# A change to a kernel

A Trainium2 kernel in raw Bass. Each change is traced through the code before it is run; then its result is given, and at the end why.

## The inputs

The reference program's inputs, by name, type and shape:

~~~text
L0_attn_x: float32 [4, 1024, 128]
L0_attn_Wq: float32 [128, 128]
L0_attn_bq: float32 [128]
L0_attn_Wk: float32 [128, 128]
L0_attn_bk: float32 [128]
L0_attn_Wv: float32 [128, 128]
L0_attn_bv: float32 [128]
L0_attn_Wo: float32 [128, 128]
L0_attn_bo: float32 [128]
L0_attn_rel_key: float32 [256, 8]
L0_ffn_w1_w: float32 [512, 128]
L0_ffn_w1_s: float32 [512]
L0_ffn_w2_w: float32 [512, 128]
L0_ffn_w2_s: float32 [512]
L0_ffn_h1_w: float32 [512, 512]
L0_ffn_h1_s: float32 [512]
L0_ffn_h2_w: float32 [512, 512]
L0_ffn_h2_s: float32 [512]
L0_ffn_w3_w: float32 [128, 512]
L0_ffn_w3_s: float32 [128]
~~~

## The kernel

This version passes the check below. Parts that the changes do not touch are left out, as marked.

~~~python
import concourse.bass as bass
from concourse import mybir
from contextlib import ExitStack
F32 = mybir.dt.float32
F32R = mybir.dt.float32r
BF16 = mybir.dt.bfloat16
ALU = mybir.AluOpType
ACT = mybir.ActivationFunctionType
AX = mybir.AxisListType
B, S, E = 4, 1024, 128
HD, H = 8, 16
P = 256
HID = 512
TOK = B * S
BLK = 128
NB = S // BLK
# ... lines 17 to 21 left out
EPS = 1e-5
# ... lines 23 to 42 left out
EVENB = 8 * EVENW + 2
# ... lines 44 to 48 left out
NU = B * H // UH
HPS = HG // 2
STEPS = 2 * NG * HPS
ESTEPS = 2 * EVEN * HPS
SETS = 2 * NG
QB = UH * NB
RCH = SCOLS // QB
FILL = BLK // RCH
MCH = 2
MASKS = FILL // MCH
BG = H // HG
DROW = B * H * S
FC = 512
NC = S // FC
# ... lines 63 to 68 stand in the diff
    return bass.AP(handle, offset, dims)
def wait_alone(eng, sem, value, passed):
    eng.wait_ge(sem, value)
    eng.sem_inc(passed, 1)
def turns(eng, n, body):
# ... lines 74 to 79 stand in the diff
        build(nc, ctx, x, Wq, bq, Wk, bk, Wv, bv, Wo, bo, rel, w1, s1, w2, s2, h1, sh1, h2, sh2, w3, s3, out)
def build(nc, ctx, x, Wq, bq, Wk, bk, Wv, bv, Wo, bo, rel, w1, s1, w2, s2, h1, sh1, h2, sh2, w3, s3, out):
    def sb(name, shape, dt=F32, where=ctx):
        return where.enter_context(nc.sbuf_tensor(name, shape, dt))
    def ps(name, shape, where=ctx):
        return where.enter_context(nc.psum_tensor(name, shape, F32))
    def sem(name):
        return ctx.enter_context(nc.semaphore(name))
# ... lines 88 to 94 left out
    ident = sb("ident", [128, 128])
    rel_w = sb("rel_w", [KROWS, P + BLK], BF16)
    vo_all = sb("vo_all", [128, UNITS * NB * 32])
    wo_sb = sb("wo_sb", [128, 128])
    bo_b = sb("bo_b", [128, 128])
# ... lines 100 to 114 stand in the diff
    one = ExitStack()
# ... lines 116 to 133 left out
    mv = sb("mv", [128, NB, 2], F32, one)
# ... lines 135 to 190 left out
    sp = nc.sync
# ... lines 192 to 198 left out
        at = (u * 2 + hg) * (HG * S)
# ... lines 200 to 208 left out
    with nc.Block() as block:
        @block.sync
        def _(sp):
            def tokens(b):
                sp.dma_start(x_all[:, b * S:(b + 1) * S].rearrange("p (t e) -> p t e", e=E),
                             ap(x.tensor, b * (S * E), [[E, 128], [128 * E, NB], [1, E]])).then_inc(s_xin, 16)
# ... lines 215 to 405 left out
            def root(b):
                act.wait_ge(s_ln, b * LNS + 3)
                nc.scalar.activation(std[:, :], var_e[:, :], ACT.Sqrt).then_inc(s_std, 1)
# ... lines 409 to 460 left out
        def _(pe):
# ... lines 462 to 513 left out
            nc.tensor.matmul(p_tr[0:1, 0:128], gap_any[:, :], ident[:, :], start=True, stop=True).then_inc(s_gsum, 1)
    pone.close()
# ... lines 516 to 526 stand in the diff
    t_alone = sem("t_alone")
    t_s = sem("t_s")
    t_add = sem("t_add")
    t_exp = sem("t_exp")
    t_pv = sem("t_pv")
    t_rel = sem("t_rel")
# ... lines 533 to 537 left out
    t_acc = sem("t_acc")
# ... lines 539 to 546 stand in the diff
    KEEP_AT = {13: 0, 23: 1}
    SUM_AT = {31: 0, STEPS + 3: 1}
# ... lines 549 to 554 stand in the diff
        hg, k = divmod(k, per)
        return odd * EVEN + k // HPS, hg, k % HPS
    def set_of(m):
        g, hg, _ = step(m * HPS)
        return g, hg
    def entries(u):
# ... lines 561 to 570 stand in the diff
    for at, entry in enumerate(order):
        SLOT_OF[entry] = at % SLOTS
# ... lines 573 to 579 stand in the diff
        CD[kind, c] = at + 1 - CA[kind, c]
    REL = {e: at + 1 for at, e in enumerate(fills)}
    def freed(eng, entry):
        before = BEFORE[entry]
        if before is None:
            return
# ... lines 586 to 591 stand in the diff
            eng.wait_ge(t_cd, CD[before])
    def filled(eng, entry):
        eng.wait_ge(t_cd, CD[entry])
        eng.wait_ge(t_ca, CA[entry])
    def fill_views(kind, c, slot):
        r = (c % FILL) * RCH
        got = p_s[slot][:, :].rearrange("p (r h i) -> p h i r", h=UH, i=NB)
# ... lines 599 to 601 left out
        got = p_s[slot][:, :].rearrange("p (r q) -> p q r", q=QB)
        return ap(even_b, NEAR[0] * BLK + r, [[EVENB * BLK, 128], [2 * BLK, QB], [1, RCH]]), got
    with nc.Block() as block:
        @block.sync
# ... lines 606 to 613 stand in the diff
                     for d, v in ((s1_c, s1), (s2_c, s2), (sh1_c, sh1), (sh2_c, sh2))]:
                sp.dma_start(dst, src).then_inc(a_small, 16)
            for u in range(1, NU):
                for half in range(2):
                    sp.wait_ge(t_rel, REL["odd", (u - 1) * FILL + (half + 1) * (FILL // 2) - 1])
                    load_rows(u, half)
                for hg in range(2):
# ... lines 621 to 626 stand in the diff
                r = m * MCH * RCH
                filled(pool, ("even", u * FILL + (m + 1) * MCH - 1))
                blocks = [[EVENB * BLK, 128], [2 * BLK, QB], [1, MCH * RCH]]
# ... lines 630 to 637 left out
            def widen(u, hg):
                if u > 0:
                    pool.wait_ge(t_pv, u * SETS - (1 - hg) * (NG - EVEN))
                at = (u * 2 + hg) * (NB * 32)
                nc.gpsimd.tensor_copy(v_sb[hg][:, :, :].rearrange("p n (h d) -> p n h d", h=HG)[:, :, :, 0:HD],
                                      vo_all[:, at:at + NB * 32].rearrange("p (n h d) -> p n h d", n=NB, h=HG)).then_inc(t_v, 1)
            for u in range(NU):
                for m in range(MASKS):
# ... lines 646 to 651 stand in the diff
                g, hg, hp = step(k)
                entry = ("scores", u * STEPS + k)
# ... lines 654 to 711 left out
            def outputs(u, hg):
                pe.wait_ge(t_acc, u * 2 + hg + 1)
                for n in range(NB):
                    at = (n % 2) * TCOLS + (n // 2) * BLK
                    last = nc.tensor.transpose(p_o[:, n * BLK:(n + 1) * BLK], o_acc[:, hg, at:at + BLK], ident[:, :])
                last.then_inc(t_otr, 1)
            def late(u, k):
                if k in PV_AT:
# ... lines 720 to 739 stand in the diff
                return ap(even_b, (h * EVENW + pos) * BLK, [[EVENB * BLK, 128], [EVENW * BLK, 2]] + dims)
# ... lines 741 to 771 left out
            def copy_fill(kind, c):
                entry = (kind, c)
                u = c // FILL
                if by_act(kind, c):
                    return
                if u > 0:
                    dve.wait_ge(t_add, u * STEPS if kind == "odd" else (u - 1) * STEPS + ESTEPS)
                dve.wait_ge(t_rel, REL[entry])
                to, got = fill_views(kind, c, SLOT_OF[entry])
                nc.vector.tensor_copy(to, got).then_inc(t_cd, 1)
# ... lines 782 to 785 left out
            def normalise(u, hg):
# ... lines 787 to 792 left out
                nc.vector.tensor_tensor(dst.rearrange("p (q d) -> p q d", d=HD), o_t[:, :, 0:HD],
                                        o_rcp[:, :].unsqueeze(2).broadcast_to([128, HG * NB, HD]),
                                        ALU.mult).then_inc(t_o, 1)
            def late(u, k):
                if k in SUM_AT:
# ... lines 798 to 803 stand in the diff
                for k in range(STEPS):
                    if u > 0:
# ... lines 806 to 817 stand in the diff
                n = u * STEPS + k
# ... lines 819 to 824 left out
            def copy_fill(kind, c):
                entry = (kind, c)
                u = c // FILL
                if not by_act(kind, c):
                    return
                if u > 0:
                    act.wait_ge(t_add, u * STEPS if kind == "odd" else (u - 1) * STEPS + ESTEPS)
                act.wait_ge(t_rel, REL[entry])
                to, got = fill_views(kind, c, SLOT_OF[entry])
                nc.scalar.activation(to, got, ACT.Copy).then_inc(t_ca, 1)
            def keep(u, hg):
                act.wait_ge(t_pv, u * SETS + (hg + 1) * EVEN)
# ... lines 837 to 842 stand in the diff
                for k in range(STEPS):
# ... lines 844 to 858 stand in the diff
    q_h = got.enter_context(nc.sbuf_tensor("q_h", [ROWS, S], BF16))
    k_h = got.enter_context(nc.sbuf_tensor("k_h", [ROWS, S], BF16))
# ... lines 861 to 882 left out
    with nc.Block() as block:
# ... lines 884 to 934 left out
        def _(dve):
# ... lines 936 to 965 left out
            with dve.If(taken(dve)):
# ... lines 967 to 1023 stand in the diff
# ... lines 1024 to 1026 left out
    def layers(n):
        got = [(n, 1, 0), (n, 1, 1), (n, 2, 0), (n, 2, 1)]
# ... lines 1029 to 1034 left out
    Z = {t: i + 1 for i, t in enumerate(TILES)}
# ... lines 1036 to 1046 left out
        at = Z[tile] - 1 - NZ
        if at < 0:
            return
        before = TILES[at]
        if before in GHI:
            eng.wait_ge(f_ghi, GHI[before])
        elif before in OUTS:
            eng.wait_ge(w_zT, OUTS[before])
        elif before in GATED:
# ... lines 1056 to 1058 left out
    def bank(tile):
        return p_z[(Z[tile] - 1) % NZ]
# ... lines 1061 to 1100 stand in the diff
                    pool.wait_ge(f_mul, at)
                    if n > 0:
                        pool.wait_ge(f_z, Z[n - 1, 3, k, 4, 0])
                    nc.gpsimd.tensor_copy(hid_hi[k][0][:, o, :], act_f[k][:, o, :]).then_inc(f_hi, 1)
                    pool.wait_ge(f_hi, at)
# ... lines 1106 to 1112 stand in the diff
                if n + 2 < B:
                    gather(n + 2)
                if n + 1 < B:
                    add_x(n + 1)
                    for k in range(NC):
# ... lines 1118 to 1147 stand in the diff
                for k in range(NC):
                    pe.wait_ge(r_oT, n * NC + k + 1)
                    for t in range(NT):
                        c = (k * NT + t) * 128
                        last = nc.tensor.matmul(p_pre[k][:, t * 128:(t + 1) * 128], oT[:, c:c + 128], wo_sb[:, :],
                                                start=True, stop=True)
                    last.then_inc(r_y, 1)
            def pre_hidden(n):
                pe.wait_ge(r_dv, n * PRE + PRE)
                for k in range(NC):
                    transposes(p_pre[k], lambda t: y[:, t, :], k * NT).then_inc(r_xtr, 1)
# ... lines 1159 to 1186 left out
            def turn(n, low_parts):
# ... lines 1188 to 1201 left out
                    layer(n + 1, 0, 0, low_parts)
# ... lines 1203 to 1223 stand in the diff
            with pe.If(low < 1):
                for n in range(B):
                    turn(n, False)
# ... lines 1227 to 1242 stand in the diff
                for k in range(NC):
# ... lines 1244 to 1254 stand in the diff
                for k in range(NC):
                    act.wait_ge(r_xtr, n * NC + k + 1)
                    nc.scalar.activation(x1T_hi[:, k * FC:(k + 1) * FC], p_pre[k][:, :], ACT.Copy).then_inc(r_hi, 1)
            def silus(n, k):
                for tile in layer_tiles(n, 0, k):
                    o = tile[4]
                    if tile[3] == 1:
                        continue
# ... lines 1263 to 1270 stand in the diff
                for tile in layer_tiles(n, l, k):
# ... lines 1272 to 1280 left out
            def outputs(n, k):
                tile = (n, 3, k, 4, 0)
                if n > 0:
                    act.wait_ge(w_tr, (n - 1) * NC + k + 1)
# ... lines 1285 to 1307 stand in the diff
                if n + 1 < B:
                    pre_oT(n + 1)
# ... lines 1310 to 1326 left out
                    silus(n + 1, 1)
# ... lines 1328 to 1360 stand in the diff
                for k in range(NC):
                    dve.wait_ge(r_y, n * NC + k + 1)
# ... lines 1363 to 1376 stand in the diff
                    dve.wait_ge(r_hi, n * NC + k + 1)
                    nc.vector.tensor_tensor(x1T_lo[:, c], p_pre[k][:, :], x1T_hi[:, c].bitcast(F32),
# ... lines 1379 to 1394 stand in the diff
                for o in range(HC):
# ... lines 1396 to 1401 left out
            def splits(n, l, k):
                for o in range(HC):
                    tile = (n, l, k, l + 1, o)
# ... lines 1405 to 1434 stand in the diff
                    pre_y(n + 1)
# ... lines 1436 to 1449 left out
                if n + 1 < B:
                    gated(n + 1, 0)
# ... lines 1452 to 1457 stand in the diff
def kernel(**inputs):
# ... lines 1459 to 1464 left out
    for name in _INS:
        a = _np.ascontiguousarray(inputs[name])
        arrays[f"in_{name}_dram"] = a
        args.append(nc.dram_tensor(f"in_{name}_dram", a.shape, _mybir.dt.from_np(a.dtype), kind="ExternalInput").ap())
    args.append(nc.dram_tensor("out_dram", (B, S, E), _mybir.dt.float32, kind="ExternalOutput").ap())
# ... lines 1470 to 1472 left out
~~~

## The check

Each version is built for the chip and then run in the instruction-level simulator with its race detector on. The run must end, and the outputs must be finite and agree with the reference within bounds. A version can fail by a data race, a semaphore race, a deadlock, NaN or inf, wrong values, a read of memory that it has not written, or a refusal by the build. The simulator fills memory that was never written with NaN and refuses most reads of bytes that still belong to an earlier tile.

## Change 1, to the kernel above

~~~diff
--- before.py
+++ after.py
@@ -63,6 +63,9 @@
 NT = FC // 128
 NZ = 4
 HC = HID // 128
+PRE, POST = 12, 5
+class First:
+    pass
 def is_first(u):
     return isinstance(u, int) and u == 0
 def ap(handle, offset, dims):
@@ -74,6 +77,25 @@
     body(0, True)
     with eng.Fori(1, n) as i:
         body(i, False)
+def statistics(nc, dve, st, mv, rs, src, chain, at, alone):
+    for t in range(NB):
+        last = nc.vector.bn_stats(st[:, t, :], src(t))
+    last.then_inc(chain, 1)
+    wait_alone(dve, chain, at, alone)
+    for t in range(NB):
+        last = nc.vector.bn_aggr(mv[:, t, :], st[:, t, :])
+    last.then_inc(chain, 1)
+    dve.wait_ge(chain, at + 1)
+    nc.vector.tensor_scalar(rs[:, :], mv[:, :, 1], EPS, None, ALU.add).then_inc(chain, 1)
+def normalised(nc, dve, ffn, n, which, src):
+    at = n * PRE + 6 + 5 * which
+    dve.wait_ge(ffn.r_sd, n * 2 + which + 1)
+    nc.vector.reciprocal(ffn.rs[:, :], ffn.rs[:, :]).then_inc(ffn.r_dv, 1)
+    dve.wait_ge(ffn.r_dv, at)
+    for t in range(NB):
+        last = nc.vector.tensor_scalar(ffn.y[:, t, :], src[:, t, :], ffn.mv[:, t, 0:1], ffn.rs[:, t:t + 1],
+                                       ALU.subtract, ALU.mult)
+    last.then_inc(ffn.r_dv, 1)
 def attention_ffn(nc, x, Wq, bq, Wk, bk, Wv, bv, Wo, bo, rel, w1, s1, w2, s2, h1, sh1, h2, sh2, w3, s3, out):
     with ExitStack() as ctx:
         ctx.enter_context(nc.allow_non_contiguous_dma(reason="small parameters"))
@@ -100,15 +122,23 @@
     s1_c, s2_c, sh1_c, sh2_c = (sb(n, [128, HC]) for n in ("s1_c", "s2_c", "sh1_c", "sh2_c"))
     s3_c = sb("s3_c", [128, 1])
     WEIGHTS = [("w1", w1, HC, E), ("w2", w2, HC, E), ("h1", h1, HC, HID), ("h2", h2, HC, HID), ("w3", w3, 1, HID)]
-    EARLY = ()
-    wnat = [sb(f"{n}_nat", [128, rows, cols]) if w in EARLY else None for w, (n, _, rows, cols) in enumerate(WEIGHTS)]
     a_small = sem("a_small")
     a_wl = [sem(f"a_wl{n}") for n in range(len(WEIGHTS))]
     def load_weight(n):
-        nc.sync.dma_start(wnat[n][:, :, :], WEIGHTS[n][1].rearrange("(r p) c -> p r c", p=128)).then_inc(a_wl[n], 16)
+        nc.sync.dma_start(ffn.nat[n][:, :, :], WEIGHTS[n][1].rearrange("(r p) c -> p r c", p=128)).then_inc(a_wl[n], 16)
     far_flag = sb("far_flag", [1, 1], mybir.dt.int32)
     operands = ExitStack()
     q_sb = [sb(f"q_sb{p}", [KROWS, HG * S], BF16, operands) for p in range(2)]
+    ffn = First()
+    rows = ExitStack()
+    ffn.y = sb("y", [128, NB, 128], F32, rows)
+    ffn.oT = sb("oT", [128, S], F32, rows)
+    ffn.x1T_hi = sb("x1T_hi", [128, S], F32R, rows)
+    ffn.x1_first = sb("x1_first", [128, NB, 128], F32, rows)
+    rows.close()
+    sb("y_room", [128, NB, 128], F32, rows)
+    ffn.x1T_lo = sb("x1T_lo", [128, S], F32R, rows)
+    rows.close()
     q_rows = sb("q_rows", [ROWS, UH * S], BF16, operands)
     k_sb = [sb(f"k_sb{p}", [KROWS, HG * S], BF16, operands) for p in range(2)]
     v_sb = [sb(f"v_sb{p}", [128, NB, HG * 32], F32, operands) for p in range(2)]
@@ -516,11 +546,23 @@
     one.close()
     largest_scores(nc, sem, ident, rel_w, far_flag, q_sb, q_dram, k_dram, m_dram, r_dram)
     two = ExitStack()
+    even = ExitStack()
+    ffn.whi = [sb(f"{n}_hi", [128, cols // 128, rows * 128], F32R, even) for n, _, rows, cols in WEIGHTS]
+    ffn.wlo = [sb(f"{n}_lo", [128, cols // 128, rows * 128], F32R, even) for n, _, rows, cols in WEIGHTS]
+    ffn.nat = [sb(f"{n}_nat", [128, rows, cols], F32, even) for n, _, rows, cols in WEIGHTS[:-1]]
+    ffn.nat.append(ffn.nat[0][:, :, :].rearrange("p (r q) c -> p r (q c)", r=1))
+    ffn.low_max = sb("low_max", [128, len(WEIGHTS)], F32, even)
+    ffn.low_any = sb("low_any", [128, 1], F32, even)
+    ffn.low_flag = sb("low_flag", [1, 1], mybir.dt.int32, even)
+    even.close()
     even_b = sb("even_b", [128, EVENB * BLK], F32, two)
     odd_b = sb("odd_b", [128, UH * ODDW * BLK], F32, two)
     probs = [sb(f"probs{p}", [128, HG, TCOLS], F32, two) for p in range(PBUFS)]
     o_acc = sb("o_acc", [128, 2, S], F32, two)
     o_rcp = sb("o_rcp", [128, HG * NB], F32, two)
+    ffn.st = sb("st3", [128, NB, 6], F32, two)
+    ffn.mv = sb("mv3", [128, NB, 2], F32, two)
+    ffn.rs = sb("rs3", [128, NB], F32, two)
     ptwo = ExitStack()
     p_s = [ps(f"p_s{p}", [128, SCOLS], ptwo) for p in range(SLOTS)]
     p_o = ps("p_o", [128, S], ptwo)
@@ -539,8 +581,15 @@
     t_otr = sem("t_otr")
     t_rcp = sem("t_rcp")
     t_o = sem("t_o")
+    ffn.w, ffn.hi, ffn.lo = sem("a_w"), sem("a_whi"), sem("a_wlo")
+    ffn.lowa, ffn.low, ffn.sum = sem("a_lowa"), sem("a_low"), sem("a_sum")
+    ffn.alone = sem("a_alone")
+    ffn.r_x, ffn.r_otr, ffn.r_oT, ffn.r_y, ffn.r_dv = (sem(n) for n in ("r_x", "r_otr", "r_oT", "r_y", "r_dv"))
+    ffn.r_sd, ffn.r_x1, ffn.r_xtr, ffn.r_hi, ffn.r_lo = (sem(n) for n in ("r_sd", "r_x1", "r_xtr", "r_hi", "r_lo"))
+    ffn.r_oc = sem("r_oc")
     ODD_AT = {0: 0, 2: 1, 4: 2, 7: 3, 9: 4, 12: 5, 14: 6, 16: 7}
     EVEN_AT = {20: 0, 21: 1, 23: 2, 24: 3, 26: 4, 27: 5, 29: 6, 30: 7}
+    ODD_LAST = {0: 0, 1: 1, 2: 2, 4: 3, 5: 4, 6: 5, 8: 6, 9: 7}
     ACT_ODD = {1, 3, 5, 7}
     ACT_EVEN = {1, 4, 6}
     PV_AT = [6, 7, 8, 10, 12, 15, 16, 18, 20, 22, 25, 26, 28, 30, 34, 35, 36, 38]
@@ -549,6 +598,18 @@
     TURN_AT = {32: 0, STEPS + 4: 1}
     NORM_AT = {33: 0, STEPS + 5: 1}
     LATEST = STEPS + 5
+    OUTPUTS, PROJECT, HIDDEN = 0, 1, 5
+    FFN_AT = {11: OUTPUTS, 15: PROJECT, 24: 2, 25: 3, 26: 4, 28: HIDDEN, 29: 6, 30: 7, 32: 8}
+    PARTS_OF = {2: [(0, 0, 1), (1, 0, 1)], 3: [(2, 0, 2)], 4: [(2, 2, 2)], 6: [(3, 0, 2)], 7: [(3, 2, 2)], 8: [(4, 0, 4)]}
+    MADE = {i: sum(len(PARTS_OF[x]) for x in PARTS_OF if x <= i) for i in PARTS_OF}
+    LAST_OF = {w: MADE[max(i for i in PARTS_OF if PARTS_OF[i][-1][0] >= w and PARTS_OF[i][0][0] <= w)] for w in range(len(WEIGHTS))}
+    ROOT_AT = {18: 0, 24: 1}
+    SPLIT_AT = {25: 2, 26: 3, 27: 4, 29: HIDDEN, 30: 6, 31: 7, 33: 8}
+    LOW_AT = {33: (0, 1), 34: (2,), STEPS - 1: (3, 4)}
+    def odd_at(u, k):
+        return (ODD_LAST if u == NU - 1 else ODD_AT).get(k)
+    def ffn_at(u, k):
+        return FFN_AT.get(k) if u == NU - 1 else None
     def step(k):
         odd, k = (0, k) if k < ESTEPS else (1, k - ESTEPS)
         per = (NG - EVEN if odd else EVEN) * HPS
@@ -561,10 +622,12 @@
         got = []
         for k in range(STEPS):
             got.append(("scores", u * STEPS + k))
-            if k in ODD_AT:
-                got.append(("odd", u * FILL + ODD_AT[k]))
+            if odd_at(u, k) is not None:
+                got.append(("odd", u * FILL + odd_at(u, k)))
             if k in EVEN_AT and u < NU - 1:
                 got.append(("even", (u + 1) * FILL + EVEN_AT[k]))
+            if ffn_at(u, k) is not None:
+                got.append(("ffn", ffn_at(u, k)))
         return got
     SLOT_OF, BEFORE = {}, {}
     order = [("even", c) for c in range(FILL)] + [e for u in range(NU) for e in entries(u)]
@@ -573,7 +636,7 @@
         BEFORE[entry] = order[at - SLOTS] if at >= SLOTS else None
     def by_act(kind, c):
         return c % FILL in (ACT_ODD if kind == "odd" else ACT_EVEN)
-    fills = [e for e in order if e[0] != "scores"]
+    fills = [e for e in order if e[0] in ("odd", "even")]
     CD, CA = {}, {}
     for at, (kind, c) in enumerate(fills):
         CA[kind, c] = sum(by_act(*e) for e in fills[:at + 1])
@@ -586,6 +649,15 @@
         kind, c = before
         if kind == "scores":
             eng.wait_ge(t_exp, c + 1)
+        elif kind == "ffn":
+            if c == OUTPUTS:
+                eng.wait_ge(ffn.r_oT, NC)
+            elif c == PROJECT:
+                eng.wait_ge(ffn.r_dv, NC)
+            elif c == HIDDEN:
+                eng.wait_ge(ffn.r_lo, NC)
+            else:
+                eng.wait_ge(ffn.lo, MADE[c])
         elif by_act(kind, c):
             eng.wait_ge(t_ca, CA[before])
         else:
@@ -606,8 +678,6 @@
         def _(sp):
             load_k(0, 1)
             load_q(0, 1)
-            for w in EARLY:
-                load_weight(w)
             for dst, src in [(wo_sb[:, :], Wo), (bo_b[:, :], ap(bo.tensor, 0, [[0, 128], [1, 128]])),
                              (s3_c[:, :], s3.rearrange("(p a) -> p a", a=1))] + \
                     [(d[:, :], ap(v.tensor, 0, [[1, 128], [128, HC]]))
@@ -621,6 +691,13 @@
                     sp.wait_ge(t_s, u * STEPS - (1 - hg) * (NG - EVEN) * HPS)
                     load_k(u, hg)
                     load_q(u, hg)
+            sp.wait_ge(t_rel, REL["odd", NU * FILL - 1])
+            sp.dma_start(ffn.x1_first[:, :, :], ap(x.tensor, 0, [[E, 128], [128 * E, NB], [1, E]])).then_inc(ffn.r_x, 16)
+            sp.wait_ge(t_add, (NU - 1) * STEPS + ESTEPS)
+            for w in range(4):
+                load_weight(w)
+            sp.wait_ge(ffn.w, 1)
+            load_weight(4)
         @block.gpsimd
         def _(pool):
             def masks(u, m):
@@ -646,6 +723,13 @@
                     masks(u, m)
                 for hg in range(2):
                     widen(u, hg)
+            pool.wait_ge(t_rel, REL["odd", NU * FILL - 1])
+            pool.wait_ge(t_o, B)
+            nc.gpsimd.tensor_copy(ffn.y[:, :, :].rearrange("p n (g d) -> p n g d", g=BG),
+                                  vo_all[:, 0:NB * 128].rearrange("p (g n d) -> p n g d", g=BG, n=NB)).then_inc(ffn.r_oc, 1)
+            pool.wait_ge(ffn.r_dv, 7)
+            pool.wait_ge(ffn.r_x, 16)
+            nc.gpsimd.tensor_tensor(ffn.x1_first[:, :, :], ffn.x1_first[:, :, :], ffn.y[:, :, :], ALU.add).then_inc(ffn.r_x1, 1)
         @block.tensor
         def _(pe):
             def scores(u, k):
@@ -720,20 +804,55 @@
                     values(u, PV_AT.index(k))
                 if k in TURN_AT:
                     outputs(u, TURN_AT[k])
+            def prepare(i):
+                entry = ("ffn", i)
+                freed(pe, entry)
+                slot = p_s[SLOT_OF[entry]]
+                if i == OUTPUTS:
+                    pe.wait_ge(ffn.r_oc, 1)
+                    for t in range(NB):
+                        last = nc.tensor.transpose(slot[:, t * 128:(t + 1) * 128], ffn.y[:, t, :], ident[:, :])
+                    last.then_inc(ffn.r_otr, NC)
+                elif i == PROJECT:
+                    pe.wait_ge(ffn.r_oT, NC)
+                    pe.wait_ge(a_small, 7 * 16)
+                    for t in range(NB):
+                        c = slice(t * 128, (t + 1) * 128)
+                        last = nc.tensor.matmul(slot[:, c], ffn.oT[:, c], wo_sb[:, :], start=True, stop=True)
+                    last.then_inc(ffn.r_y, NC)
+                elif i == HIDDEN:
+                    pe.wait_ge(ffn.r_dv, PRE)
+                    for t in range(NB):
+                        last = nc.tensor.transpose(slot[:, t * 128:(t + 1) * 128], ffn.y[:, t, :], ident[:, :])
+                    last.then_inc(ffn.r_xtr, NC)
+                else:
+                    c = 0
+                    for w, k0, nk in PARTS_OF[i]:
+                        pe.wait_ge(a_wl[w], 16)
+                        for k in range(k0, k0 + nk):
+                            for r in range(WEIGHTS[w][2]):
+                                last = nc.tensor.transpose(slot[:, c:c + 128], ffn.nat[w][:, r, k * 128:(k + 1) * 128],
+                                                           ident[:, :])
+                                c += 128
+                    last.then_inc(ffn.w, 1)
             for c in range(FILL):
                 relative("even", c)
             for u in range(NU):
                 for k in range(STEPS):
                     scores(u, k)
-                    if k in ODD_AT:
-                        relative("odd", u * FILL + ODD_AT[k])
+                    if odd_at(u, k) is not None:
+                        relative("odd", u * FILL + odd_at(u, k))
                     if k in EVEN_AT and u < NU - 1:
                         relative("even", (u + 1) * FILL + EVEN_AT[k])
+                    if ffn_at(u, k) is not None:
+                        prepare(ffn_at(u, k))
                     if u > 0:
                         late(u - 1, k + STEPS)
                     late(u, k)
             for k in range(STEPS, LATEST + 1):
                 late(NU - 1, k)
+            pe.wait_ge(ffn.low, 2)
+            nc.tensor.matmul(p_s[0][0:1, 0:128], ffn.low_any[:, :], ident[:, :], start=True, stop=True).then_inc(ffn.sum, 1)
         @block.vector
         def _(dve):
             def even_term(h, pos, dims):
@@ -798,6 +917,48 @@
                     sum_up(u, SUM_AT[k])
                 if k in NORM_AT:
                     normalise(u, NORM_AT[k])
+            def split(i):
+                slot = p_s[SLOT_OF["ffn", i]]
+                if i == HIDDEN:
+                    dve.wait_ge(ffn.r_hi, NC)
+                    nc.vector.tensor_tensor(ffn.x1T_lo[:, :], slot[:, :], ffn.x1T_hi[:, :].bitcast(F32),
+                                            ALU.subtract).then_inc(ffn.r_lo, NC)
+                    return
+                c, made = 0, MADE[i] - len(PARTS_OF[i])
+                for w, k0, nk in PARTS_OF[i]:
+                    n = nk * WEIGHTS[w][2] * 128
+                    made += 1
+                    dve.wait_ge(ffn.hi, made)
+                    nc.vector.tensor_tensor(ffn.wlo[w][:, k0:k0 + nk, :].rearrange("p k c -> p (k c)"), slot[:, c:c + n],
+                                            ffn.whi[w][:, k0:k0 + nk, :].rearrange("p k c -> p (k c)").bitcast(F32),
+                                            ALU.subtract).then_inc(ffn.lo, 1)
+                    c += n
+            def first_y():
+                dve.wait_ge(ffn.r_y, NC)
+                slot = p_s[SLOT_OF["ffn", PROJECT]]
+                nc.vector.tensor_tensor(ffn.y[:, :, :], slot[:, :].rearrange("p (t e) -> p t e", e=E),
+                                        bo_b[:, :].unsqueeze(1).broadcast_to([128, NB, 128]), ALU.add).then_inc(ffn.r_dv, NC)
+                dve.wait_ge(ffn.r_dv, NC)
+                statistics(nc, dve, ffn.st, ffn.mv, ffn.rs, lambda t: ffn.y[:, t, :], ffn.r_dv, 3, ffn.alone)
+            def first_again():
+                dve.wait_ge(ffn.r_x1, 1)
+                statistics(nc, dve, ffn.st, ffn.mv, ffn.rs, lambda t: ffn.x1_first[:, t, :], ffn.r_dv, 8, ffn.alone)
+            def first(k):
+                if k == 16:
+                    first_y()
+                elif k == 19:
+                    normalised(nc, dve, ffn, 0, 0, ffn.y)
+                elif k == 22:
+                    first_again()
+                elif k == 25:
+                    normalised(nc, dve, ffn, 0, 1, ffn.x1_first)
+                if k in SPLIT_AT:
+                    split(SPLIT_AT[k])
+            def any_low():
+                dve.wait_ge(ffn.lowa, len(WEIGHTS))
+                nc.vector.tensor_scalar(ffn.low_max[:, :], ffn.low_max[:, :], 0.0, None, ALU.is_gt).then_inc(ffn.low, 1)
+                dve.wait_ge(ffn.low, 1)
+                nc.vector.tensor_reduce(out=ffn.low_any[:, :], in_=ffn.low_max[:, :], op=ALU.max, axis=AX.X).then_inc(ffn.low, 1)
             for c in range(FILL):
                 copy_fill("even", c)
             for u in range(NU):
@@ -806,12 +967,18 @@
                         late(u - 1, k + STEPS)
                     late(u, k)
                     add(u, k)
-                    if k in ODD_AT:
-                        copy_fill("odd", u * FILL + ODD_AT[k])
+                    if odd_at(u, k) is not None:
+                        copy_fill("odd", u * FILL + odd_at(u, k))
                     if k in EVEN_AT and u < NU - 1:
                         copy_fill("even", (u + 1) * FILL + EVEN_AT[k])
+                    if u == NU - 1:
+                        first(k)
             for k in range(STEPS, LATEST + 1):
                 late(NU - 1, k)
+                if k in SUM_AT:
+                    any_low()
+            dve.wait_ge(ffn.sum, 1)
+            nc.vector.tensor_reduce(out=ffn.low_flag[:, :], in_=p_s[0][0:1, 0:128], op=ALU.max, axis=AX.X).then_inc(ffn.low, 1)
         @block.scalar
         def _(act):
             def exps(u, k):
@@ -837,6 +1004,33 @@
                 if u > 0:
                     act.wait_ge(t_otr, (u - 1) * 2 + hg + 1)
                 nc.scalar.activation(o_acc[:, hg, :], p_o[:, :], ACT.Copy).then_inc(t_ev, 1)
+            def prepare(i):
+                slot = p_s[SLOT_OF["ffn", i]]
+                if i == OUTPUTS:
+                    act.wait_ge(ffn.r_otr, NC)
+                    nc.scalar.activation(ffn.oT[:, :], slot[:, :], ACT.Copy).then_inc(ffn.r_oT, NC)
+                elif i == HIDDEN:
+                    act.wait_ge(ffn.r_xtr, NC)
+                    nc.scalar.activation(ffn.x1T_hi[:, :], slot[:, :], ACT.Copy).then_inc(ffn.r_hi, NC)
+                elif i in PARTS_OF:
+                    act.wait_ge(ffn.w, sorted(PARTS_OF).index(i) + 1)
+                    c = 0
+                    for w, k0, nk in PARTS_OF[i]:
+                        n = nk * WEIGHTS[w][2] * 128
+                        nc.scalar.activation(ffn.whi[w][:, k0:k0 + nk, :].rearrange("p k c -> p (k c)"), slot[:, c:c + n],
+                                             ACT.Copy).then_inc(ffn.hi, 1)
+                        c += n
+            def root(which):
+                act.wait_ge(ffn.r_dv, (5, 10)[which])
+                nc.scalar.activation(ffn.rs[:, :], ffn.rs[:, :], ACT.Sqrt).then_inc(ffn.r_sd, 1)
+            def low_sum(w):
+                act.wait_ge(ffn.lo, max(LAST_OF[w], LAST_OF[2]))
+                if w > 0:
+                    act.wait_ge(ffn.lowa, w)
+                size = WEIGHTS[w][2] * WEIGHTS[w][3]
+                nc.scalar.activation(ffn.nat[2][:, :, :].rearrange("p r c -> p (r c)")[:, 0:size],
+                                     ffn.wlo[w][:, :, :].rearrange("p j c -> p (j c)").bitcast(F32), ACT.Abs,
+                                     accum_out=ffn.low_max[:, w:w + 1]).then_inc(ffn.lowa, 1)
             for c in range(FILL):
                 copy_fill("even", c)
             for u in range(NU):
@@ -844,15 +1038,21 @@
                     if k in KEEP_AT:
                         keep(u, KEEP_AT[k])
                     exps(u, k)
-                    if k in ODD_AT:
-                        copy_fill("odd", u * FILL + ODD_AT[k])
+                    if odd_at(u, k) is not None:
+                        copy_fill("odd", u * FILL + odd_at(u, k))
                     if k in EVEN_AT and u < NU - 1:
                         copy_fill("even", (u + 1) * FILL + EVEN_AT[k])
+                    if u == NU - 1:
+                        if k in ROOT_AT:
+                            root(ROOT_AT[k])
+                        if k in FFN_AT:
+                            prepare(FFN_AT[k])
+                        for w in LOW_AT.get(k, ()):
+                            low_sum(w)
     ptwo.close()
     two.close()
     operands.close()
-    stage3(nc, sb, ps, sem, ident, vo_all, x, out, WEIGHTS, EARLY, wnat, load_weight, a_wl, a_small, wo_sb, bo_b,
-           s1_c, s2_c, sh1_c, sh2_c, s3_c)
+    stage3(nc, sb, ps, sem, ident, vo_all, x, out, WEIGHTS, ffn, wo_sb, bo_b, s1_c, s2_c, sh1_c, sh2_c, s3_c)
 def largest_scores(nc, sem, ident, rel_w, far_flag, q_sb, q_dram, k_dram, m_dram, r_dram):
     W = 4 * BLK
     got = ExitStack()
@@ -967,57 +1167,33 @@
                 nc.vector.memset(terms[:, :, 0:BLK], 0.0).then_inc(e_zero, 1)
                 turns(dve, HEADS, head)
     got.close()
-def stage3(nc, sb, ps, sem, ident, vo_all, x, out, WEIGHTS, EARLY, wnat, load_weight, a_wl, a_small, wo_sb, bo_b,
-           s1_c, s2_c, sh1_c, sh2_c, s3_c):
-    whi = [sb(f"{n}_hi", [128, cols // 128, rows * 128], F32R) for n, _, rows, cols in WEIGHTS]
-    wlo = [sb(f"{n}_lo", [128, cols // 128, rows * 128], F32R) for n, _, rows, cols in WEIGHTS]
-    x1_all = sb("x1_all", [128, TOK])
-    x1T_hi = sb("x1T_hi", [128, S], F32R)
-    x1T_lo = sb("x1T_lo", [128, S], F32R)
+def stage3(nc, sb, ps, sem, ident, vo_all, x, out, WEIGHTS, ffn, wo_sb, bo_b, s1_c, s2_c, sh1_c, sh2_c, s3_c):
+    whi, wlo = ffn.whi, ffn.wlo
+    y, oT, x1T_hi, x1T_lo = ffn.y, ffn.oT, ffn.x1T_hi, ffn.x1T_lo
     act_f = [sb(f"act_f{k}", [128, HC, FC]) for k in range(NC)]
-    o_cur = sb("o_cur", [128, NB, 128])
-    oT = sb("oT", [128, S])
-    y = sb("y", [128, NB, 128])
+    sb("rows_room", [128, 4 * S])
+    x1_rest = sb("x1_rest", [128, TOK - S])
     zT = sb("zT", [128, S])
-    res = sb("res", [128, NB, 128])
-    st3, st4 = (sb(n, [128, NB, 6]) for n in ("st3", "st4"))
-    mv3, mv4 = (sb(n, [128, NB, 2]) for n in ("mv3", "mv4"))
-    low_max = sb("low_max", [128, len(WEIGHTS)])
-    low_any = sb("low_any", [128, 1])
-    low_flag = sb("low_flag", [1, 1], mybir.dt.int32)
-    ve3, sd3, rs3, nm3, ve4, sd4, rs4 = (sb(n, [128, NB]) for n in ("ve3", "sd3", "rs3", "nm3", "ve4", "sd4", "rs4"))
-    nat = ExitStack()
-    for w, (n, _, rows, cols) in enumerate(WEIGHTS):
-        if wnat[w] is None:
-            wnat[w] = sb(f"{n}_nat", [128, rows, cols], F32, nat)
-    nat.close()
+    res = [sb(f"res{p}", [128, NB, 128]) for p in range(2)]
+    sb("even_room", [128, EVENB * BLK - 224])
     hid_hi = [[sb(f"hid{k}_{l}_hi", [128, HC, FC], F32R) for l in range(2)] for k in range(NC)]
     hid_lo = [[sb(f"hid{k}_{l}_lo", [128, HC, FC], F32R) for l in range(2)] for k in range(NC)]
+    st4 = sb("st4", [128, NB, 6])
+    mv4 = sb("mv4", [128, NB, 2])
+    rs4 = sb("rs4", [128, NB])
+    o_cur = sb("o_cur", [128, NB, 128])
     p_z = [ps(f"p_z{k}", [128, FC]) for k in range(NZ)]
     p_pre = [ps(f"p_pre{k}", [128, FC]) for k in range(NC)]
     p_post = [ps(f"p_post{k}", [128, FC]) for k in range(NC)]
-    a_alone = sem("a_alone")
-    a_w = sem("a_w")
-    a_whi, a_wlo = sem("a_whi"), sem("a_wlo")
-    a_low = sem("a_low")
-    a_lowa = sem("a_lowa")
-    a_sum = sem("a_sum")
-    r_x = sem("r_x")
-    r_oc0 = sem("r_oc0")
-    r_oc = sem("r_oc")
-    r_otr, r_oT = sem("r_otr"), sem("r_oT")
-    r_y = sem("r_y")
-    r_dv = sem("r_dv")
-    r_sd = sem("r_sd")
-    r_x1 = sem("r_x1")
-    r_xtr, r_hi, r_lo = sem("r_xtr"), sem("r_hi"), sem("r_lo")
+    r_x, r_otr, r_oT, r_y, r_dv = ffn.r_x, ffn.r_otr, ffn.r_oT, ffn.r_y, ffn.r_dv
+    r_sd, r_x1, r_xtr, r_hi, r_lo = ffn.r_sd, ffn.r_x1, ffn.r_xtr, ffn.r_hi, ffn.r_lo
     f_z = sem("f_z")
     f_act = sem("f_act")
     f_mul = sem("f_mul")
     f_hi, f_lo0 = sem("f_hi"), sem("f_lo0")
     f_ghi, f_lo = sem("f_ghi"), sem("f_lo")
     w_zT, w_tr, w_dv, w_sd, w_sum, w_out = (sem(n) for n in ("w_zT", "w_tr", "w_dv", "w_sd", "w_sum", "w_out"))
-    PRE, POST = 14, 5
+    w_last = sem("w_last")
     def layer_tiles(n, l, k):
         if l == 0:
             return [(n, 0, k, w, o) for o in range(HC) for w in range(2)]
@@ -1061,40 +1237,37 @@
     def heads_of(n):
         return vo_all[:, n * (NB * 128):(n + 1) * (NB * 128)].rearrange("p (g n d) -> p n g d", g=BG, n=NB)
     def x1_rows(n):
-        return x1_all[:, n * S:(n + 1) * S].rearrange("p (t e) -> p t e", e=E)
-    wbanks = [(w, k, rows) for w, (_, _, rows, cols) in enumerate(WEIGHTS) for k in range(cols // 128)]
-    def last_bank(w):
-        return max(i for i, (k, _, _) in enumerate(wbanks) if k == w) + 1
+        if n == 0:
+            return ffn.x1_first[:, :, :]
+        return x1_rest[:, (n - 1) * S:n * S].rearrange("p (t e) -> p t e", e=E)
     with nc.Block() as block:
         @block.sync
         def _(sp):
             def tokens(n):
                 sp.dma_start(x1_rows(n), ap(x.tensor, n * (S * E), [[E, 128], [128 * E, NB], [1, E]])).then_inc(r_x, 16)
-            for w in range(len(WEIGHTS)):
-                if w not in EARLY:
-                    load_weight(w)
-                if w == 1:
-                    tokens(0)
             for n in range(1, B):
                 sp.wait_ge(r_x, n * 16)
                 tokens(n)
             for n in range(B):
-                sp.wait_ge(w_sum, n + 1)
+                if n < B - 1:
+                    sp.wait_ge(w_sum, n + 1)
+                else:
+                    sp.wait_ge(w_last, 1)
                 sp.dma_start(ap(out.tensor, n * (S * E), [[E, 128], [128 * E, NB], [1, E]]),
-                             res[:, :, :]).then_inc(w_out, 16)
+                             res[n % 2][:, :, :]).then_inc(w_out, 16)
             sp.wait_ge(w_out, 16 * B)
         @block.gpsimd
         def _(pool):
             def gather(n):
                 pool.wait_ge(r_otr, n * NC)
-                nc.gpsimd.tensor_copy(o_cur[:, :, :].rearrange("p n (g d) -> p n g d", g=BG), heads_of(n)).then_inc(r_oc, 1)
+                nc.gpsimd.tensor_copy(o_cur[:, :, :].rearrange("p n (g d) -> p n g d", g=BG), heads_of(n)).then_inc(ffn.r_oc, 1)
             def add_x(n):
-                pool.wait_ge(r_dv, n * PRE + 8)
+                pool.wait_ge(r_dv, n * PRE + 7)
                 pool.wait_ge(r_x, n * 16 + 16)
                 nc.gpsimd.tensor_tensor(x1_rows(n), x1_rows(n), y[:, :, :], ALU.add).then_inc(r_x1, 1)
             def add_x1(n):
                 pool.wait_ge(w_dv, n * POST + POST)
-                nc.gpsimd.tensor_tensor(res[:, :, :], res[:, :, :], x1_rows(n), ALU.add).then_inc(w_sum, 1)
+                nc.gpsimd.tensor_tensor(res[n % 2][:, :, :], res[n % 2][:, :, :], x1_rows(n), ALU.add).then_inc(w_sum, 1)
             def split(n, k):
                 for o in range(HC):
                     at = gate(n, k, o)
@@ -1106,7 +1279,6 @@
                     nc.gpsimd.tensor_tensor(hid_lo[k][0][:, o, :], act_f[k][:, o, :], hid_hi[k][0][:, o, :].bitcast(F32),
                                             ALU.subtract).then_inc(f_lo0, 1)
             gather(1)
-            add_x(0)
             for k in range(NC):
                 split(0, k)
             for n in range(B):
@@ -1118,30 +1290,15 @@
                         split(n + 1, k)
                 if n > 0:
                     add_x1(n - 1)
-            add_x1(B - 1)
         @block.tensor
         def _(pe):
-            def weight_bank(i):
-                w, k, rows = wbanks[i]
-                if k == 0:
-                    pe.wait_ge(a_wl[w], 16)
-                if i >= NZ:
-                    pe.wait_ge(a_whi, i - NZ + 1)
-                    pe.wait_ge(a_wlo, i - NZ + 1)
-                for r in range(rows):
-                    last = nc.tensor.transpose(p_z[i % NZ][:, r * 128:(r + 1) * 128],
-                                               wnat[w][:, r, k * 128:(k + 1) * 128], ident[:, :])
-                last.then_inc(a_w, 1)
             def transposes(dst, src, t0):
                 for t in range(NT):
                     last = nc.tensor.transpose(dst[:, t * 128:(t + 1) * 128], src(t0 + t), ident[:, :])
                 return last
             def pre_outputs(n):
-                if n == 0:
-                    pe.wait_ge(r_oc0, 1)
-                else:
-                    pe.wait_ge(r_oc, n)
-                    pe.wait_ge(r_lo, n * NC)
+                pe.wait_ge(ffn.r_oc, n + 1)
+                pe.wait_ge(r_lo, n * NC)
                 for k in range(NC):
                     transposes(p_pre[k], lambda t: o_cur[:, t, :], k * NT).then_inc(r_otr, 1)
             def pre_project(n):
@@ -1203,21 +1360,11 @@
                 layer(n, 3, 1, low_parts)
                 if n + 1 < B:
                     layer(n + 1, 0, 1, low_parts)
-            pe.wait_ge(a_small, 7 * 16)
-            weight_bank(0)
-            weight_bank(1)
-            pre_outputs(0)
-            pre_project(0)
-            for i in range(2, len(wbanks)):
-                weight_bank(i)
-            pe.wait_ge(a_wlo, len(wbanks))
-            pre_hidden(0)
+            pe.wait_ge(ffn.lo, len(WEIGHTS) + 2)
             layer(0, 0, 0, True)
             layer(0, 0, 1, True)
-            pe.wait_ge(a_low, 2)
-            nc.tensor.matmul(p_post[0][0:1, 0:128], low_any[:, :], ident[:, :], start=True, stop=True).then_inc(a_sum, 1)
-            pe.wait_ge(a_low, 3)
-            low = pe.value_load(low_flag[0:1, 0:1], min_val=0, max_val=1)
+            pe.wait_ge(ffn.low, 3)
+            low = pe.value_load(ffn.low_flag[0:1, 0:1], min_val=0, max_val=1)
             with pe.If(low > 0):
                 for n in range(B):
                     turn(n, True)
@@ -1227,16 +1374,6 @@
             post_transpose(B - 1)
         @block.scalar
         def _(act):
-            def weight_bank(i):
-                w, k, rows = wbanks[i]
-                act.wait_ge(a_w, i + 1)
-                nc.scalar.activation(whi[w][:, k, :], p_z[i % NZ][:, 0:rows * 128], ACT.Copy).then_inc(a_whi, 1)
-            def low_sum(w):
-                act.wait_ge(a_wlo, last_bank(w))
-                size = wlo[w].shape[1] * wlo[w].shape[2]
-                to = act_f[w % 2][:, :, :].rearrange("p j c -> p (j c)")[:, 0:size]
-                nc.scalar.activation(to, wlo[w][:, :, :].rearrange("p j c -> p (j c)").bitcast(F32), ACT.Abs,
-                                     accum_out=low_max[:, w:w + 1]).then_inc(a_lowa, 1)
             def pre_oT(n):
                 if n > 0:
                     act.wait_ge(r_y, n * NC)
@@ -1244,11 +1381,11 @@
                     act.wait_ge(r_otr, n * NC + k + 1)
                     nc.scalar.activation(oT[:, k * FC:(k + 1) * FC], p_pre[k][:, :], ACT.Copy).then_inc(r_oT, 1)
             def pre_root(n, which):
-                act.wait_ge(r_dv, n * PRE + (5, 11)[which])
-                nc.scalar.activation(sd3[:, :], ve3[:, :], ACT.Sqrt).then_inc(r_sd, 1)
+                act.wait_ge(r_dv, n * PRE + (5, 10)[which])
+                nc.scalar.activation(ffn.rs[:, :], ffn.rs[:, :], ACT.Sqrt).then_inc(r_sd, 1)
             def post_root(n):
                 act.wait_ge(w_dv, n * POST + 3)
-                nc.scalar.activation(sd4[:, :], ve4[:, :], ACT.Sqrt).then_inc(w_sd, 1)
+                nc.scalar.activation(rs4[:, :], rs4[:, :], ACT.Sqrt).then_inc(w_sd, 1)
             def pre_hi(n):
                 if n > 0:
                     act.wait_ge(f_z, Z[n - 1, 0, 1, 1, HC - 1])
@@ -1263,8 +1400,6 @@
                     act.wait_ge(f_z, Z[tile])
                     if n > 0:
                         act.wait_ge(f_lo, hid(n - 1, 2, k, o))
-                    else:
-                        act.wait_ge(a_lowa, len(WEIGHTS))
                     nc.scalar.activation(act_f[k][:, o, :], bank(tile)[:, :], ACT.Silu,
                                          scale=s1_c[:, o:o + 1]).then_inc(f_act, 1)
             def gelus(n, l, k):
@@ -1285,23 +1420,6 @@
                 act.wait_ge(f_z, Z[tile])
                 nc.scalar.activation(zT[:, k * FC:(k + 1) * FC], bank(tile)[:, :], ACT.Copy,
                                      scale=s3_c[:, 0:1]).then_inc(w_zT, 1)
-            nc.scalar.activation(o_cur[:, :, :].rearrange("p n (g d) -> p n g d", g=BG), heads_of(0),
-                                 ACT.Copy).then_inc(r_oc0, 1)
-            LOW_AFTER = {4: 0, 5: 1, 8: 2}
-            act.wait_ge(a_small, 7 * 16)
-            weight_bank(0)
-            weight_bank(1)
-            pre_oT(0)
-            pre_root(0, 0)
-            for i in range(2, len(wbanks)):
-                if i == 8:
-                    pre_root(0, 1)
-                weight_bank(i)
-                if i in LOW_AFTER:
-                    low_sum(LOW_AFTER[i])
-            low_sum(3)
-            low_sum(4)
-            pre_hi(0)
             silus(0, 0)
             silus(0, 1)
             for n in range(B):
@@ -1328,33 +1446,6 @@
             post_root(B - 1)
         @block.vector
         def _(dve):
-            def weight_bank(i):
-                w, k, rows = wbanks[i]
-                dve.wait_ge(a_whi, i + 1)
-                nc.vector.tensor_tensor(wlo[w][:, k, :], p_z[i % NZ][:, 0:rows * 128],
-                                        whi[w][:, k, :].bitcast(F32), ALU.subtract).then_inc(a_wlo, 1)
-            def statistics(st, mv, ve, src, chain, at):
-                for t in range(NB):
-                    last = nc.vector.bn_stats(st[:, t, :], src(t))
-                last.then_inc(chain, 1)
-                wait_alone(dve, chain, at, a_alone)
-                for t in range(NB):
-                    last = nc.vector.bn_aggr(mv[:, t, :], st[:, t, :])
-                last.then_inc(chain, 1)
-                dve.wait_ge(chain, at + 1)
-                nc.vector.tensor_scalar(ve[:, :], mv[:, :, 1], EPS, None, ALU.add).then_inc(chain, 1)
-            def normalised(n, which, src):
-                at = n * PRE + 6 * (1 + which)
-                dve.wait_ge(r_sd, n * 2 + which + 1)
-                nc.vector.reciprocal(rs3[:, :], sd3[:, :]).then_inc(r_dv, 1)
-                dve.wait_ge(r_dv, at)
-                nc.vector.scalar_tensor_tensor(out=nm3[:, :], in0=mv3[:, :, 0], scalar=-1.0, in1=rs3[:, :],
-                                               op0=ALU.mult, op1=ALU.mult).then_inc(r_dv, 1)
-                dve.wait_ge(r_dv, at + 1)
-                for t in range(NB):
-                    last = nc.vector.tensor_scalar(y[:, t, :], src[:, t, :], rs3[:, t:t + 1], nm3[:, t:t + 1],
-                                                   ALU.mult, ALU.add)
-                last.then_inc(r_dv, 1)
             def pre_y(n):
                 if n > 0:
                     dve.wait_ge(r_xtr, n * NC)
@@ -1363,14 +1454,14 @@
                     nc.vector.tensor_tensor(y[:, k * NT:(k + 1) * NT, :], p_pre[k][:, :].rearrange("p (t e) -> p t e", e=E),
                                             bo_b[:, :].unsqueeze(1).broadcast_to([128, NT, 128]), ALU.add).then_inc(r_dv, 1)
                 dve.wait_ge(r_dv, n * PRE + 2)
-                statistics(st3, mv3, ve3, lambda t: y[:, t, :], r_dv, n * PRE + 3)
+                statistics(nc, dve, ffn.st, ffn.mv, ffn.rs, lambda t: y[:, t, :], r_dv, n * PRE + 3, ffn.alone)
             def pre_scale(n):
-                normalised(n, 0, y)
+                normalised(nc, dve, ffn, n, 0, y)
             def pre_again(n):
                 dve.wait_ge(r_x1, n + 1)
-                statistics(st3, mv3, ve3, lambda t: x1_rows(n)[:, t, :], r_dv, n * PRE + 9)
+                statistics(nc, dve, ffn.st, ffn.mv, ffn.rs, lambda t: x1_rows(n)[:, t, :], r_dv, n * PRE + 8, ffn.alone)
             def pre_xh(n):
-                normalised(n, 1, x1_rows(n))
+                normalised(nc, dve, ffn, n, 1, x1_rows(n))
             def pre_lo(n):
                 for k in range(NC):
                     c = slice(k * FC, (k + 1) * FC)
@@ -1379,16 +1470,16 @@
                                             ALU.subtract).then_inc(r_lo, 1)
             def post_statistics(n):
                 dve.wait_ge(w_tr, n * NC + NC)
-                statistics(st4, mv4, ve4, lambda t: p_post[t // NT][:, (t % NT) * 128:(t % NT + 1) * 128],
-                           w_dv, n * POST + 1)
+                statistics(nc, dve, st4, mv4, rs4, lambda t: p_post[t // NT][:, (t % NT) * 128:(t % NT + 1) * 128],
+                           w_dv, n * POST + 1, ffn.alone)
             def post_out(n):
                 dve.wait_ge(w_sd, n + 1)
-                nc.vector.reciprocal(rs4[:, :], sd4[:, :]).then_inc(w_dv, 1)
+                nc.vector.reciprocal(rs4[:, :], rs4[:, :]).then_inc(w_dv, 1)
                 dve.wait_ge(w_dv, n * POST + 4)
-                if n > 0:
-                    dve.wait_ge(w_out, n * 16)
+                if n > 1:
+                    dve.wait_ge(w_out, (n - 1) * 16)
                 for t in range(NB):
-                    last = nc.vector.tensor_scalar(res[:, t, :], p_post[t // NT][:, (t % NT) * 128:(t % NT + 1) * 128],
+                    last = nc.vector.tensor_scalar(res[n % 2][:, t, :], p_post[t // NT][:, (t % NT) * 128:(t % NT + 1) * 128],
                                                    mv4[:, t, 0:1], rs4[:, t:t + 1], ALU.subtract, ALU.mult)
                 last.then_inc(w_dv, 1)
             def gated(n, k):
@@ -1405,30 +1496,8 @@
                     dve.wait_ge(f_ghi, GHI[tile])
                     nc.vector.tensor_tensor(hid_lo[k][l % 2][:, o, :], act_f[k][:, o, :],
                                             hid_hi[k][l % 2][:, o, :].bitcast(F32), ALU.subtract).then_inc(f_lo, 1)
-            dve.wait_ge(a_small, 7 * 16)
-            weight_bank(0)
-            weight_bank(1)
-            pre_y(0)
-            for i in range(2, 5):
-                weight_bank(i)
-            pre_scale(0)
-            for i in range(5, 8):
-                weight_bank(i)
-            pre_again(0)
-            for i in range(8, 10):
-                weight_bank(i)
-            pre_xh(0)
-            for i in range(10, len(wbanks)):
-                weight_bank(i)
-            pre_lo(0)
-            dve.wait_ge(a_lowa, len(WEIGHTS))
-            nc.vector.tensor_scalar(low_max[:, :], low_max[:, :], 0.0, None, ALU.is_gt).then_inc(a_low, 1)
-            dve.wait_ge(a_low, 1)
-            nc.vector.tensor_reduce(out=low_any[:, :], in_=low_max[:, :], op=ALU.max, axis=AX.X).then_inc(a_low, 1)
             gated(0, 0)
             gated(0, 1)
-            dve.wait_ge(a_sum, 1)
-            nc.vector.tensor_reduce(out=low_flag[:, :], in_=p_post[0][0:1, 0:128], op=ALU.max, axis=AX.X).then_inc(a_low, 1)
             for n in range(B):
                 splits(n, 1, 0)
                 if n + 1 < B:
@@ -1452,6 +1521,8 @@
                     gated(n + 1, 1)
             post_statistics(B - 1)
             post_out(B - 1)
+            dve.wait_ge(w_dv, B * POST)
+            nc.vector.tensor_tensor(res[(B - 1) % 2][:, :, :], res[(B - 1) % 2][:, :, :], x1_rows(B - 1), ALU.add).then_inc(w_last, 1)
 _INS = ['L0_attn_x', 'L0_attn_Wq', 'L0_attn_bq', 'L0_attn_Wk', 'L0_attn_bk', 'L0_attn_Wv', 'L0_attn_bv', 'L0_attn_Wo',
         'L0_attn_bo', 'L0_attn_rel_key', 'L0_ffn_w1_w', 'L0_ffn_w1_s', 'L0_ffn_w2_w', 'L0_ffn_w2_s', 'L0_ffn_h1_w',
         'L0_ffn_h1_s', 'L0_ffn_h2_w', 'L0_ffn_h2_s', 'L0_ffn_w3_w', 'L0_ffn_w3_s']
~~~

### Trace

1. The diff, hunk by hunk.
 - PRE becomes 12, and `statistics` and `normalised` move to module level.
 - `ffn` tensors are laid under `q_rows` (`rows`) and under `even_b` (`even`). `st3/mv3/rs3` join `two`. Semaphores move ahead of stage 2.
 - The tables FFN_AT, PARTS_OF, SPLIT_AT, LOW_AT, ODD_LAST are added. `entries`, `freed` and `fills` learn the kind "ffn".
 - SP loads x rows and weights late in the last unit. Pool gathers batch 0 and adds x.
 - PE, DVE and ACT get `prepare`, `split`, `first`, `root`, `low_sum`, `any_low`.
 - Stage 3 loses its first-batch prologue, gains two `res` buffers, and moves the last add to DVE with `w_last`.

2. Constants. `len(PV_AT)` = 18 = SETS gives NG = 9. HG = 4 and HPS = 2, so STEPS = 36. EVEN_AT starting at 20 suits ESTEPS = 20. NU = 8, FILL = 8, NC = 2. Three 4 KiB slots plus the 4 KiB `p_o` fill PSUM, so SLOTS = 3 at most, and 3 is taken below.

3. Is `q_rows` dead before `y` and `x1_first` land? Pool and SP both do `wait_ge(t_rel, REL["odd", NU * FILL - 1])`, the last relative matmul, since the last unit issues no even fills. `y+oT+x1T_hi+x1_first` is 4 × 4 KiB, the size of `q_rows` (8 × 1024 bf16). Closed.

4. `x1T_lo` is allocated after `y_room`, so it shares bytes with `oT`. Can one trample the other? In stage 2 `split(HIDDEN)` waits r_hi, which follows r_xtr, behind PROJECT's reads of `oT` on PE; the Trainium skill page on TensorE says matmuls complete in program order. In stage 3 `pre_oT(n+1)` waits r_otr from transposes issued after `layer(n,0,*)`; `pre_lo(n+1)` waits r_hi, after the projection. No overlap.

5. Is `even_b` dead when weights arrive? SP waits `t_add >= (NU-1)*STEPS+ESTEPS`, the threshold that guards even refills. `whi` waits ffn.w, which waits a_wl; `wlo` waits ffn.hi. nat[4] aliases nat[0]: `sp.wait_ge(ffn.w, 1)` follows part 2, which transposes all of w1 and w2. Good.

6. Sizes under `even_b`: hi 512+512+2048+2048+512 = 5632 floats, lo the same, nat 5120; 16384 floats = 65536 B. Three small tensors at 32 B each give 65632. Even fills step `2 * BLK` over QB = 64, which suggests EVENW = 16, so EVENB = 130 and `even_b` is 66560 B. `even_room` is 896 B less, 65664. The live weights and `low_flag` lie below `hid_hi`.

7. Stage 3 addresses: act_f 16 KiB sits on `q_sb`; rows_room 16 KiB on `q_rows`; x1_rest 12 + zT 4 on `k_sb`; res 8 on `v_sb`. All match, so `ffn.y` and the rest survive. Does `o_cur` reach `st3/mv3/rs3`? From the end of `even_b`, `o_cur` ends at 65536−896+288+4096 = 69024. `st3` starts at 4096·ODDW + 8192·PBUFS + 8320. ODDW and PBUFS are left out; 9 and 3, or 7 and 4, give 69760, just clear. The 224-float trim fits an intent to clear it, but this cannot be settled from printed lines. The stage 2 SBUF total cannot be formed either; growth is 288 B.

8. Slots. PE issues scores, odd, even, ffn, the same order as `entries`. Run: s24, f2, s25, f3, s26, f4, s27, s28, f5, s29, f6, s30, f7, s31, s32, f8, s33, s34, s35. s26 waits lo ≥ 2, from DVE `split(2)` at k=25. s27 waits lo ≥ 3 (k=26). f5 waits lo ≥ 4 (k=27). s30 waits r_lo (k=29). s31 waits lo ≥ 5 (k=30). f8 waits lo ≥ 6 (k=31). s35 waits lo ≥ 7 (k=33). Each DVE step needs only scores already issued. No cycle.

9. ODD_LAST start: s0, o0, s1, o1, s2, o2, s3. s2 waits the DVE copy of o0 after add 0; s3 waits the ACT copy of o1 after exps 1. Fine. OUTPUTS at 11 waits r_oc, whose pool waits are t_o ≥ 4 (units 0 and 1, batch 0's sixteen heads), long met, and the one on t_rel, which the last odd fill at k = 9 meets.

10. r_dv for batch 0: `first_y` +2, statistics 3, 4, 5; root waits 5; normalised 6, 7; pool waits 7; statistics 8, 9, 10; root waits 10; normalised 11, 12 = PRE. DVE at 19 waits ACT's root at 18; DVE at 25 waits ACT's root at 24, which stands before `prepare(2)`. In-place `rs` is waited across engines on both sides.

11. MADE = {2:2, 3:3, 4:4, 6:5, 7:6, 8:7}; LAST_OF = 2, 2, 4, 6, 7. `low_sum` overwrites nat[2] after lo ≥ 4, when both h1 parts are transposed; `lowa >= w` orders the scratch writes. ffn.w reaches 6, matching the sorted index. Stage 3 waits lo ≥ 7, which is reached.

12. PSUM collision: in part 2 ACT reads the second half (bank 2) while DVE subtracts the first (bank 1); later parts are single instructions, DVE after ACT. `p_s[0]` is written at the end after low ≥ 2, behind DVE's last split, and behind the exps PE's value products consume. Closed.

13. Carry into stage 3: r_oc = 1, gather(1) makes 2, `pre_outputs(1)` waits 2. r_x = 16 lets tokens(1) start. r_otr, r_oT, r_y, r_xtr, r_hi, r_lo each stand at 2 = NC. Removed a_small and a_lowa waits are covered by PROJECT's wait and `any_low`.

14. `res`: n=2 waits w_out 16, n=3 waits 32, matching the two-buffer reuse. Pool's adds cover n = 0..2; DVE waits `w_dv >= 20` and does n = 3, raising w_last; x1_rows(3) was already waited through r_x1. SP waits match.

15. Compute instructions raise a semaphore by NC = 2. The Trainium skill's overview says compute semaphores go by 1, while the language allows a value argument; whether the build objects is not shown. Every wait on these counts is consistent with 2.

16. Weighing: waits, counts, slots and aliases close. What stays open is the unseen ODDW/PBUFS layout, the SBUF total and the increment of 2. The riskiest new access is the weight DMA into `even_b`, closed by `sp.wait_ge(t_add, (NU - 1) * STEPS + ESTEPS)`. The forecast is a pass.

Verdict before the run: it passes the check (chance of passing: 77 in 100).

### Result

The version failed with a semaphore race.

~~~text
SemaphoreRace: DVE (I-12048) waits for semaphore $209 w_out >= 16, which can be met by SP (I-8601) (incremented it to 16) and also by SP (I-8603) (incremented it to 32): on hardware the wait may pass after either.
~~~

## Trying a fix

The message says that DVE's `w_out >= 16` can be met by SP's I-8601, which brought the count to 16, and by I-8603, which brought it to 32. The wait is `post_out(2)`: `dve.wait_ge(w_out, (n - 1) * 16)` means that output 0 has left `res[0]`. SP issues output 1 after `w_sum >= 2` alone, so both stores can be in flight, and 16 may be made of parts of both. Formerly `n * 16` counted every store issued. The line with `(n - 1) * 16` sets it off; step 14 checked only the totals. The wait for 32 at n = 3 counts every store issued by then only if output 2 is also kept behind. A repair must order each store's increments after the earlier store's. One SP wait does so for both thresholds and keeps both buffers.

~~~diff
--- before.py
+++ after.py
@@ -1254,4 +1254,6 @@
                 else:
                     sp.wait_ge(w_last, 1)
+                if n > 0:
+                    sp.wait_ge(w_out, n * 16)
                 sp.dma_start(ap(out.tensor, n * (S * E), [[E, 128], [128 * E, NB], [1, E]]),
                              res[n % 2][:, :, :]).then_inc(w_out, 16)
~~~

Store n starts only after `w_out` has reached n * 16, so the increments towards 32 follow those that make 16, and likewise for 32 and 48. The loads through `r_x` already follow this pattern. SP waits only on stores it has issued, so no cycle arises, and no semaphore or space is added. What remains is a second fault hidden behind this late message, such as one in the final add or in the layout; that risk is modest. Chance of passing: 88 in 100.

The patched version passed the check.

The run confirms the patch, though not on a chip. It cures the fault: each store's increments now follow the earlier store's. It gives up the overlap of two output stores; both `res` buffers stay. One clause of the cause is loose: "counts every store issued by then only if output 2 is also kept behind". With the patch output 2 may already be issued when DVE waits for 32; the wait is safe because its increments come after those counted. "A repair must order each store's increments after the earlier store's" is too strict: with one semaphore per `res` buffer, output 2 would be ordered after DVE's wait, and outputs 0 and 1 could still overlap. The patch also orders more than the fault needs: the last store's increments were already ordered after DVE's wait for 32, through `w_last`.

## Why change 1 failed

The rule is from the Trainium skill's DMA page: two DMAs in flight on one semaphore can fill each other's counts. An increment that a wait did not count is safe when ordered after that wait, or after the increments it counted. Before the change, DVE's wait from n = 1 supplied that order. A chip is exposed too: the engines finish independently, so `res[0]` could be overwritten while one still reads it.

The trace in hindsight. Step 14 went wrong: "`res`: n=2 waits w_out 16, n=3 waits 32, matching the two-buffer reuse." It never asked which DMAs could be in flight when DVE waits. Step 16 carried the error on: its "waits, counts, slots and aliases close" is false for this wait.

The printed code shows it. In the failing version `post_out(1)` has no output wait left, and the old `if n > 0` stands beside the new `if n > 1` in the diff. The input loads show the contrast: `sp.wait_ge(r_x, n * 16)` precedes each `tokens(n)`.

Steps 15 and 16 left the increment of 2 open. The build accepted it: the failing version reached the simulator, and the patched version keeps those lines and passes.

To carry over. When a change lets more DMAs on one semaphore be in flight, as a doubled output buffer can, list those that can be in flight at each wait on it. A wait for fewer than all of their increments does not show that the DMAs it means to count have finished, unless the later increments are ordered after the ones it counts or after the wait.
